# A change to a kernel

A Trainium2 kernel in Tile for eight cores. Each change is traced through the code before it is run; then its result is given, and at the end why.

## The inputs

From the reference program:

~~~python
kernel_name = 'mk_adaln_d2_jaxref_r8_2eeb36'
~~~

The reference program's inputs, by name, type and shape, before any split over the cores:

~~~text
L0_attn_x: bfloat16 [16, 512, 128]
L0_attn_Wq: bfloat16 [128, 512]
L0_attn_Wk: bfloat16 [128, 512]
L0_attn_Wv: bfloat16 [128, 512]
L0_attn_Wout: bfloat16 [512, 128]
L0_attn_bout: bfloat16 [128]
L0_ffn_w_gate: bfloat16 [128, 8]
L0_ffn_w_expert: bfloat16 [128, 128]
L0_ffn_b_expert: bfloat16 [128]
L0_c: bfloat16 [16, 128]
L0_wmod: bfloat16 [128, 768]
L1_attn_Wq: bfloat16 [128, 128]
L1_attn_Wk: bfloat16 [128, 128]
L1_attn_Wv: bfloat16 [128, 128]
L1_attn_bias_table: bfloat16 [255, 16]
L1_attn_ln_gamma: bfloat16 [128]
L1_attn_ln_beta: bfloat16 [128]
L1_ffn_w_router: bfloat16 [128, 8]
L1_ffn_w_gating: bfloat16 [128, 8]
L1_ffn_w_gate: bfloat16 [8, 128, 512]
L1_ffn_w_up: bfloat16 [8, 128, 512]
L1_ffn_w_down: bfloat16 [8, 512, 128]
L1_c: bfloat16 [16, 128]
L1_wmod: bfloat16 [128, 768]
~~~

## The kernel

This version passes the check below. Parts that the changes do not touch are left out, as marked.

~~~python
import numpy as np
import ml_dtypes
import concourse.bass as bass
import concourse.tile as tile
from concourse import mybir
F32 = mybir.dt.float32
BF = mybir.dt.bfloat16
AF = mybir.ActivationFunctionType
OP = mybir.AluOpType
AX = mybir.AxisListType
GROUP = [list(range(8))]
def input_shard_spec():
    return {}
def _consts():
    ident = np.eye(128, dtype=np.float32)
    ustrict = np.triu(np.ones((128, 128), np.float32), 1)
    ones = np.ones((128, 128), np.float32)
    e0 = np.zeros((128, 128), np.float32)
    e0[0, :] = 1.0
    anti = ident[::-1].copy()
    return np.concatenate([ident, ustrict, ones, e0, anti], axis=1).astype(ml_dtypes.bfloat16)
# ... lines 22 to 24 left out
        out[p, (p // 8) % 4] = 1.0
    out[:, 4:12] = 8.0 - np.arange(8)[None, :]
    out[:, 12:16] = -0.5
    return out
def cols(k):
    return slice(256 * (k // 2) + k % 2, 256 * (k // 2) + 256, 2)
# ... lines 31 to 51 stand in the diff
    def sb(self, shape, dt, name, pool=None):
# ... lines 53 to 58 stand in the diff
        return self.pp.tile(list(shape), dt, name="st", tag="st", bufs=3)
    def dma(self, out, in_, eng=None):
        return (eng or self.nc.sync).dma_start(out=out, in_=in_)
    def setup(self):
        nc, ins, v, g = self.nc, self.ins, self.nc.vector, self.nc.gpsimd
# ... lines 64 to 69 stand in the diff
        dma(cst[:], cw[:, :], nc.scalar)
        self.ident, self.ustrict, self.ones, self.e0, self.anti = (cst[:, i * 128:(i + 1) * 128] for i in range(5))
        self.wmod = [sb([128, 768], BF, f"wmod{l}") for l in range(2)]
        dma(self.wmod[0][:, 0:256], ins["L0_wmod"][:, 0:256], nc.scalar)
        pid = self.pid = nc.sync.partition_id()
        self.x0 = []
        def loadx(s):
            x0 = sb([128, 4, 128], BF, f"x0_{s}")
            src = ins["L0_attn_x"][:, :, :][bass.ds(pid + 8 * s, 1), :, :]
            dma(x0[:].rearrange("p (kk j) d -> p kk (j d)", j=2), src.rearrange("o (kk p j) d -> (o p) kk (j d)", kk=2, j=2))
            self.x0.append(x0)
        def load(name, shape, src, eng=None):
            t = sb(shape, BF, name)
            dma(t[:], src, eng)
            return t
        loadx(0)
        cc = sb([128, 4], BF, "cc")
        for l in range(2):
            src = ins[f"L{l}_c"][:, :].rearrange("(s r) d -> r d s", s=2)[bass.ds(pid, 1), :, :]
            dma(cc[:, 2 * l:2 * l + 2], src.rearrange("o d s -> (o d) s"))
        self.wq = load("wq", [128, 512], ins["L0_attn_Wq"][:, :], nc.scalar)
        self.wk = load("wk", [128, 512], ins["L0_attn_Wk"][:, :], nc.scalar)
        self.wv = load("wv", [128, 512], ins["L0_attn_Wv"][:, :])
        loadx(1)
        dma(self.wmod[0][:, 256:768], ins["L0_wmod"][:, 256:768])
        dma(self.wmod[1][:], ins["L1_wmod"][:, :])
        cw32 = nc.inline_tensor(_consts32(), name="cst_f32")
        c32 = sb([128, 16], F32, "c32")
        dma(c32[:], cw32[:, :])
        self.hmask = c32[:, 0:4]
        self.erank = c32[:, 4:12]
        rm = nc.inline_tensor(np.tril(np.ones((8, 8), np.float32), -1).reshape(8, 1, 8), name="rmask_t")
        self.rmask = sb([128, 8], F32, "rmask")
        dma(self.rmask[:], rm[:, :, :][bass.ds(pid, 1), :, :].rearrange("o a r -> (o a) r").to_broadcast([128, 8]))
        self.wout = load("wout", [128, 4, 128], ins["L0_attn_Wout"][:, :].rearrange("(c p) d -> p c d", p=128))
        self.wg0 = load("wg0", [128, 8], ins["L0_ffn_w_gate"][:, :])
        self.we0 = load("we0", [128, 128], ins["L0_ffn_w_expert"][:, :])
        def loadrow(name, n=128):
            t = sb([128, n], BF, name + "_r")
            dma(t[:], ins[name][:].unsqueeze(0).to_broadcast([128, n]))
# ... lines 110 to 112 left out
        self.w1 = {n: load(f"w1{n}", [128, 128], ins[f"L1_attn_W{n}"][:, :]) for n in "qkv"}
        tab = self.tab = sb([128, 2, 16], BF, "tab")
        g.memset(tab[:], 0.0)
        bt = ins["L1_attn_bias_table"]
        dma(tab[:, 0, :], bt[0:128, :])
        dma(tab[0:127, 1, :], bt[128:255, :])
# ... lines 119 to 121 left out
        dma(wr[:, 0:8], ins["L1_ffn_w_router"][:, :])
        dma(wr[:, 8:16], ins["L1_ffn_w_gating"][:, :])
        self.wr = wr
        self.tbrow = sb([128, 16], BF, "tbrow")
        dma(self.tbrow[:], bt[254:255, :].to_broadcast([128, 16]))
        e1 = sb([128, 4], F32, "sc_e")
        nc.scalar.activation(e1[:], cc[:], AF.Exp, scale=-1.0)
        v.tensor_scalar(e1[:], e1[:], 1.0, None, OP.add)
        v.reciprocal(e1[:], e1[:])
        self.sc = sb([128, 4], BF, "sc")
        v.tensor_tensor(self.sc[:], cc[:], e1[:], OP.mult)
        self.modP = [sb([128, 6, 2], F32, f"modP{l}") for l in range(2)]
# ... lines 134 to 140 stand in the diff
        nc, v = self.nc, self.nc.vector
        ps = self.mm([128, 6, 2])
        for i in range(a, b):
            nc.tensor.matmul(ps[:, i, :], lhsT=self.wmod[l][:, i * 128:(i + 1) * 128], rhs=self.sc[:, 2 * l:2 * l + 2], start=True, stop=True)
        m = self.modP[l]
        v.tensor_copy(m[:, a:b, :], ps[:, a:b, :])
        for i in (1, 4):
            if a <= i < b:
                v.tensor_scalar(m[:, i, :], m[:, i, :], 1.0, None, OP.add)
    def setup2(self):
        nc, ins, v, g = self.nc, self.ins, self.nc.vector, self.nc.gpsimd
        sb, dma, sc = self.sb, self.dma, self.sc
# ... lines 153 to 156 left out
        for s in range(2):
            t = sb([128, 4, 16, 9], BF, f"vaug1_{s}")
            g.memset(t[:, :, :, 8:9], 1.0)
            self.vaug1.append(t)
        self.gbP = sb([128, 2], F32, "gbP")
        self.clamp(self.gbP[:], self.modP[1][:, 5, :], [128, 2], "gbPt")
        self.woutG, self.weG, self.bias0, self.bias1, self.gg, self.gbeta = [], [], [], [], [], []
        for s in range(2):
            ps = self.mm([128, 3, 128])
            for i, (l, idx) in enumerate(((0, 2), (0, 5), (1, 2))):
                nc.tensor.matmul(ps[:, i, :], lhsT=sc[:, 2 * l + s:2 * l + s + 1].to_broadcast([128, 128]), rhs=self.wmod[l][:, idx * 128:(idx + 1) * 128], start=True, stop=True)
            raw = self.tmp([128, 3, 128], F32, "gBr")
            v.tensor_copy(raw[:], ps[:])
            yield
            gB = self.tmp([128, 3, 128], F32, "gB", 2)
            self.clamp(gB[:], raw[:], [128, 3, 128], "gBt")
            yield
            wo = sb([128, 4, 128], BF, f"woutG{s}")
            g.tensor_tensor(wo[:], self.wout[:], gB[:, 0, :].unsqueeze(1).to_broadcast([128, 4, 128]), OP.mult)
            b0 = sb([128, 128], BF, f"bias0{s}")
            g.tensor_tensor(b0[:], self.bout[:], gB[:, 0, :], OP.mult)
# ... lines 178 to 181 left out
            gg = sb([128, 128], F32, f"gg{s}")
# ... lines 183 to 192 left out
        self.w1T = {}
# ... lines 194 to 203 left out
        ps = self.mm([16, 2, 128], BF)
        for i in range(2):
            nc.tensor.transpose(ps[:, i, :], self.tab[:, i, :], self.ident)
# ... lines 207 to 213 left out
        dma(extd[:, :], ext[:])
        TB = sb([128, 16, 384], BF, "TB")
        ed = extd[:, :]
        dma(TB[:], bass.AP(ed.tensor, 0, [[1, 128], [512, 16], [1, 384]]))
        self.TB = TB
        t254p = sb([128, 4, 4, 8], BF, "t254p")
        g.tensor_copy(t254p[:], self.tbrow[:].rearrange("p (b s) -> p s b", s=4).unsqueeze(3).to_broadcast([128, 4, 4, 8]))
        self.t254p = t254p
        yield
    def clamp(self, out, in_, shape, name):
        v = self.nc.vector
        a = self.tmp(shape, F32, name + "a")
        b = self.tmp(shape, F32, name + "b")
        v.tensor_scalar(a[:], in_, 0.0, 2.0, OP.is_ge, OP.mult)
        v.scalar_tensor_tensor(b[:], in_, -1.0, in_, OP.mult, OP.max)
        v.tensor_scalar(b[:], b[:], 0.25, None, OP.max)
        v.scalar_tensor_tensor(out, a[:], -1.0, b[:], OP.add, OP.mult)
    def load_late(self, after):
        ins = self.ins
        E = mybir.EngineType
        for name, shape, src in (
            ("wg", [128, 8, 512], ins["L1_ffn_w_gate"][:, :, :].rearrange("e h f -> h e f")),
            ("wu", [128, 8, 512], ins["L1_ffn_w_up"][:, :, :].rearrange("e h f -> h e f")),
            ("wd", [128, 8, 4, 128], ins["L1_ffn_w_down"][:, :, :].rearrange("e (c p) h -> p e c h", p=128)),
        ):
            t = self.sb(shape, BF, name)
            d = self.dma(t[:], src)
            self.after(d, after)
# ... lines 242 to 282 stand in the diff
                ps = self.mm([128, 512])
                nc.tensor.matmul(ps[:], lhsT=w[:, m * 128:(m + 1) * 128], rhs=hT[:], start=True, stop=True)
                if s == 0 and m == 0 and w is self.wk:
                    nc.scalar.copy(t[:, m, :], ps[:])
                else:
                    v.tensor_copy(t[:, m, :], ps[:])
                yield
        yield from qk(0)
        for c in range(4):
            ps = self.mm([128, 512])
            nc.tensor.matmul(ps[:], lhsT=hT[:, c * 128:(c + 1) * 128], rhs=self.wv[:], start=True, stop=True)
            v.tensor_copy(self.vaug0[s][:, c, :, 0:64], ps[:].rearrange("p (h d) -> p h d", h=8))
            yield
        for m in range(1, 4):
            yield from qk(m)
    def l0_attn(self, s):
# ... lines 299 to 305 stand in the diff
            if i < 16:
                m, c = i // 4, i % 4
# ... lines 308 to 316 stand in the diff
                P = Ps.pop(i - 2)
                if c == 0:
                    acc = self.st()
                for a in range(2):
                    for k in range(4):
                        nc.tensor.matmul(acc[:, a, k * 65:k * 65 + 65], lhsT=P[:, a, cols(k)], rhs=va[:, c, 2 * m + a, :], start=(c == 0 and k == 0), stop=(c == 3), skip_group_check=True)
                if c == 3:
                    raw = self.tmp([128, 2, 4, 65], F32, "raw", 2)
                    v.tensor_copy(raw[:].rearrange("p a k d -> p a (k d)"), acc[:, :, 0:260])
                    v.reciprocal(rec[:, 2 * m:2 * m + 2, :], raw[:, :, :, 64])
                    g = nc.gpsimd if m < 3 else v
                    for a in range(2):
                        g.tensor_tensor(on[:, :, m * 128 + a * 64:m * 128 + a * 64 + 64], raw[:, a, :, 0:64], rec[:, 2 * m + a, :].unsqueeze(2).to_broadcast([128, 4, 64]), OP.mult)
            yield
# ... lines 331 to 354 stand in the diff
        for k in range(4):
            nc.tensor.matmul(ps[:, k, :], lhsT=hT[:, cols(k)], rhs=self.wg0[:], start=True, stop=True)
        sb = lambda sh, dt, n: self.sb(sh, dt, f"{n}_{s}")
        bc = lambda t: t.unsqueeze(2).to_broadcast([128, 4, 8])
        mx = sb([128, 4], F32, "r_mx")
        v.tensor_reduce(mx[:], ps[:], AX.X, OP.max)
        lm = sb([128, 4, 8], F32, "r_lm")
        v.tensor_tensor(lm[:], ps[:], bc(mx[:]), OP.subtract)
        ex = sb([128, 4, 8], F32, "r_ex")
# ... lines 364 to 387 stand in the diff
            nc.tensor.matmul(pl[:, kk:kk + 2, :], lhsT=self.ustrict, rhs=mask[:, k:k + 1, :].to_broadcast([128, 2, 8]), start=(k == 0), stop=False, skip_group_check=True)
        for k in range(2):
            nc.tensor.matmul(pl[:, 2:4, :], lhsT=self.ones, rhs=mask[:, k:k + 1, :].to_broadcast([128, 2, 8]), start=False, stop=False, skip_group_check=True)
# ... lines 391 to 416 stand in the diff
        ps = self.mm([128, 4, 128])
        for k in range(4):
            nc.tensor.matmul(ps[:, k, :], lhsT=self.h2T[s][:, cols(k)], rhs=self.weG[s][:], start=True, stop=False)
            nc.tensor.matmul(ps[:, k, :], lhsT=self.e0, rhs=self.bias1[s][:], start=False, stop=True)
        x2 = sb([128, 4, 128], F32, "x2")
# ... lines 422 to 470 stand in the diff
        scale = 128 ** -0.5
# ... lines 472 to 490 stand in the diff
                half, s2, c = units[i - 1]
                ss = 2 * half + s2
                P2 = Ps.pop(i - 1)
# ... lines 494 to 501 stand in the diff
            yield
        self.o1[s] = o1
    def l1_post(self, s):
        nc, v, g = self.nc, self.nc.vector, self.nc.gpsimd
# ... lines 506 to 524 stand in the diff
            nc.tensor.matmul(ps[:, k].rearrange("p a e -> p (a e)"), lhsT=hT[:, cols(k)], rhs=self.wr[:], start=True, stop=True)
        mx = sb([128, 4, 2], F32, "f_mx")
        v.tensor_reduce(mx[:], ps[:], AX.X, OP.max)
        lm = sb([128, 4, 2, 8], F32, "f_lm")
        v.tensor_tensor(lm[:], ps[:], mx[:].unsqueeze(3).to_broadcast([128, 4, 2, 8]), OP.subtract)
        er = sb([128, 2, 4, 8], F32, "f_er")
# ... lines 531 to 537 stand in the diff
        v.tensor_tensor(p[:], er[:, 0], er[:, 1], OP.mult)
        sp_ = sb([128, 4], F32, "f_sp")
        v.tensor_reduce(sp_[:], p[:], AX.X, OP.add)
        q = sb([128, 4], F32, "f_q")
        v.tensor_tensor(q[:], sr[:, 0], sr[:, 1], OP.mult)
        v.scalar_tensor_tensor(sp_[:], q[:], 1e-9, sp_[:], OP.mult, OP.add)
# ... lines 544 to 550 stand in the diff
        cwT = sb([8, 512], BF, "f_cwT")
        v.tensor_copy(cwT[:].rearrange("e (kk p j) -> e kk j p", kk=2, j=2), pc[:].rearrange("e (kk j) p -> e kk j p", j=2))
        cd = nc.dram_tensor(f"cwd{s}", [1, 4096], BF)
# ... lines 554 to 616 stand in the diff
~~~

## The check

Each version is built for the chip and then run in the instruction-level simulator with its race detector on. The run must end, and the outputs must be finite and agree with the reference within bounds. A version can fail by a data race, a semaphore race, a deadlock, NaN or inf, wrong values, a read of memory that it has not written, or a refusal by the build. The simulator fills memory that was never written with NaN and refuses most reads of bytes that still belong to an earlier tile. Tile gives a tile its slot at its first write; tiles of one tag take their slots in the order in which the code first writes them, while other ready work may be reordered; a deadlock over slots is found when the kernel is built. The race detector takes semaphore waits and drains, with what follows from them, as order. Queue order serves between TensorE's matmuls and transposes, except in the row-tile case below; on another engine it does not order a compute instruction's write after an earlier compute instruction's read, whatever the distance. It also counts as data races, when nothing orders them, two engines on one PSUM bank and 32-partition quadrant, reads included; two matmuls from different row tiles of one tiling mode into one bank and quadrant; and two Pool instructions in which different Q7 cores both read or both write the same 16 partitions, the cores being counted from each operand's start partition. A wait on an engine's compute instruction covers its earlier compute instructions. Most reads of SBUF or PSUM bytes last written under another tensor's name are refused, padding included.

## Change 1, to the kernel above

~~~diff
--- before.py
+++ after.py
@@ -31,21 +31,28 @@
 def chain(*gens):
     for g in gens:
         yield from g
-def merge(main, side, ratio=3, tc=None):
-    def step():
-        if tc is None:
-            return next(side, main) is main
-        with tc.high_priority():
-            return next(side, main) is main
+def merge(tc, main, *sides):
+    live = [[g, n, hp] for g, n, hp in sides]
+    def step(x):
+        if x[2]:
+            with tc.high_priority():
+                return next(x[0], main) is main
+        return next(x[0], main) is main
     for _ in main:
-        if side is not None:
-            for _ in range(ratio):
-                if step():
-                    side = None
+        for x in list(live):
+            for _ in range(x[1]):
+                if step(x):
+                    live.remove(x)
                     break
-    while side is not None:
-        if step():
-            side = None
+    while live:
+        for x in list(live):
+            for _ in range(x[1]):
+                if step(x):
+                    live.remove(x)
+                    break
+def wait(n):
+    for _ in range(n):
+        yield
 class Kern:
     def __init__(self, tc, ins, out):
         self.tc, self.nc, self.ins, self.out = tc, tc.nc, ins, out
@@ -53,6 +60,8 @@
         return (pool or self.sp).tile(shape, dt, name=name)
     def tmp(self, shape, dt, tag, bufs=1):
         return self.wp.tile(shape, dt, name=tag, tag=tag, bufs=bufs)
+    def b4(self):
+        return self.wp.tile([128, 2080], BF, name="b4", tag="b4", bufs=9)
     def mm(self, shape, dt=F32):
         return self.pp.tile(shape, dt, name="mm", tag="mm", bufs=2)
     def st(self, shape=(128, 2, 512), dt=F32):
@@ -64,6 +73,11 @@
         sb, dma = self.sb, self.dma
         self.mhalf = sb([128, 4], F32, "mhalf")
         g.memset(self.mhalf[:], -0.5)
+        warm = sb([128, 512], BF, "warm")
+        v.memset(warm[:], 0.0)
+        wps = self.mm([128, 512])
+        for _ in range(12):
+            nc.tensor.matmul(wps[:], lhsT=warm[:, 0:128], rhs=warm[:], start=True, stop=True)
         nc.scalar.preload_act_table_set("exp_and_others")
         cw = nc.inline_tensor(_consts(), name="cst_bf")
         cst = sb([128, 640], BF, "cst")
@@ -134,7 +148,7 @@
         self.modcols(0, 0, 2)
         self.vaug0, self.vaug1 = [], []
         for s in range(2):
-            t = sb([128, 4, 8, 65], BF, f"vaug0_{s}")
+            t = self.b4()[:].rearrange("p (c h d) -> p c h d", c=4, h=8)
             g.memset(t[:, :, :, 64:65], 1.0)
             self.vaug0.append(t)
     def modcols(self, l, a, b):
@@ -242,41 +256,47 @@
             setattr(self, name, t)
     def after(self, a, b):
         self.tc.add_manual_dep(a.ins, b.ins.name, mybir.DependencyInfo(mybir.DependencyClass.NoSync, mybir.DependencyReason.DATA), reason="order")
-    def normalize(self, xt, name):
-        nc, v = self.nc, self.nc.vector
+    def normalize(self, xt, name, first=None):
+        nc, v, g = self.nc, self.nc.vector, self.nc.gpsimd
         st = self.sb([128, 4, 6], F32, name + "_st")
         mv = self.sb([128, 4, 2], F32, name + "_mv")
-        for k in range(4):
-            v.bn_stats(st[:, k, :], xt[:, k, :])
-        yield
-        for k in range(4):
-            v.bn_aggr(mv[:, k, :], st[:, k, :])
         rs = self.sb([128, 4], F32, name + "_rs")
-        g = nc.gpsimd
-        g.tensor_scalar(rs[:], mv[:, :, 1], 1e-5, None, OP.add)
-        g.tensor_tensor(rs[:], rs[:], self.mhalf, OP.pow)
-        yield
+        for z in range(2):
+            ks = slice(2 * z, 2 * z + 2)
+            for k in (2 * z, 2 * z + 1):
+                i = v.bn_stats(st[:, k, :], xt[:, k, :])
+                if first is not None:
+                    self.after(i, first)
+            for k in (2 * z, 2 * z + 1):
+                v.bn_aggr(mv[:, k, :], st[:, k, :])
+            g.tensor_scalar(rs[:, ks], mv[:, ks, 1], 1e-5, None, OP.add)
+            g.tensor_tensor(rs[:, ks], rs[:, ks], self.mhalf[:, 0:2], OP.pow)
         return rs, mv
-    def ln_mod_T(self, xt, l, s, which, name):
+    def ln_mod_T(self, xt, l, s, which, name, first=None, lat=4, on_act=False):
         nc, v = self.nc, self.nc.vector
-        rs, mv = yield from self.normalize(xt, name)
+        rs, mv = self.normalize(xt, name, first)
         xn = self.tmp([128, 4, 128], BF, "xn", 2)
         for k in range(4):
             v.tensor_scalar(xn[:, k, :], xt[:, k, :], mv[:, k, 0:1], rs[:, k:k + 1], OP.subtract, OP.mult)
-        yield
-        ps = self.mm([128, 4, 128], BF)
-        for k in range(4):
-            nc.tensor.transpose(ps[:, k, :], xn[:, k, :], self.ident)
+        yield from wait(lat)
         hT = self.sb([128, 512], BF, name + "_hT")
         m = self.modP[l]
-        v.tensor_scalar(hT[:].rearrange("d (kk p j) -> d kk j p", kk=2, j=2), ps[:].rearrange("d (kk j) p -> d kk j p", j=2), m[:, 3 * which + 1, s:s + 1], m[:, 3 * which, s:s + 1], OP.mult, OP.add)
-        yield
+        sc, sh = m[:, 3 * which + 1, s:s + 1], m[:, 3 * which, s:s + 1]
+        for kk in range(2):
+            ps = self.mm([128, 2, 128], BF)
+            for j in range(2):
+                nc.tensor.transpose(ps[:, j, :], xn[:, 2 * kk + j, :], self.ident)
+            o = hT[:, 256 * kk:256 * kk + 256].rearrange("d (p j) -> d j p", j=2)
+            if on_act and kk == 1:
+                nc.scalar.activation(o, ps[:], AF.Identity, bias=sh, scale=sc)
+            else:
+                v.tensor_scalar(o, ps[:], sc, sh, OP.mult, OP.add)
+            yield
         return hT
     def l0_pre(self, s):
         nc, v = self.nc, self.nc.vector
-        hT = yield from self.ln_mod_T(self.x0[s], 0, s, 0, f"l0a{s}")
-        qT = self.tmp([128, 4, 512], BF, "qk", 4)
-        kT = self.tmp([128, 4, 512], BF, "qk", 4)
+        hT = yield from self.ln_mod_T(self.x0[s], 0, s, 0, f"l0a{s}", self.first_exp if s else None, 4 if s else 0)
+        qT, kT = (self.b4()[:, 0:2048].rearrange("p (m t) -> p m t", m=4) for _ in range(2))
         self.q0[s], self.k0[s] = qT, kT
         def qk(m):
             for w, t in ((self.wq, qT), (self.wk, kT)):
@@ -299,7 +319,7 @@
         nc, v = self.nc, self.nc.vector
         qT, kT, va = self.q0[s], self.k0[s], self.vaug0[s]
         rec = self.rec[:, s, 0:32].rearrange("p (h k) -> p h k", k=4)
-        on = self.tmp([128, 4, 512], BF, "on0", 2)
+        on = self.b4()[:, 0:2048].rearrange("p (k f) -> p k f", k=4)
         self.on[s] = on
         Ps, acc = {}, None
         for i in range(18):
@@ -308,9 +328,9 @@
                 st = self.st()
                 for a in range(2):
                     nc.tensor.matmul(st[:, a, :], lhsT=kT[64 * a:64 * a + 64, m, c * 128:(c + 1) * 128], rhs=qT[64 * a:64 * a + 64, m, :], start=True, stop=True)
-                P = Ps[i] = self.wp.tile([128, 2, 512], BF, name="P", tag="P", bufs=6)
+                P = Ps[i] = self.wp.tile([128, 2, 512], BF, name="P", tag="P", bufs=7)
                 e = nc.scalar.activation(P[:], st[:], AF.Exp, scale=0.125)
-                if not hasattr(self, "first_exp"):
+                if self.first_exp is None:
                     self.first_exp = e
             if i >= 2:
                 m, c = (i - 2) // 4, (i - 2) % 4
@@ -331,24 +351,28 @@
     def l0_post(self, s):
         nc, v = self.nc, self.nc.vector
         on = self.on[s]
-        oT = self.tmp([128, 4, 4, 128], BF, "oT0")
+        oT = self.b4()[:, 0:2048].rearrange("p (m k t) -> p m k t", m=4, k=4)
         for m in range(4):
+            if m == 3:
+                yield from wait(2)
             ps = self.mm([128, 4, 128], BF)
             for k in range(4):
                 nc.tensor.transpose(ps[:, k, :], on[:, k, m * 128:(m + 1) * 128], self.ident)
             v.tensor_copy(oT[:, m, :, :], ps[:])
-            yield
-        ps = self.mm([128, 4, 128])
-        for k in range(4):
-            for m in range(4):
-                nc.tensor.matmul(ps[:, k, :], lhsT=oT[:, m, k, :], rhs=self.woutG[s][:, m, :], start=(m == 0), stop=False)
-            nc.tensor.matmul(ps[:, k, :], lhsT=self.e0, rhs=self.bias0[s][:], start=False, stop=True)
+            if m % 2:
+                yield
         x1 = self.sb([128, 4, 128], F32, f"x1_{s}")
-        v.tensor_tensor(x1[:], ps[:], self.x0[s][:], OP.add)
+        for z in range(2):
+            ps = self.mm([128, 2, 128])
+            for k in range(2):
+                for m in range(4):
+                    nc.tensor.matmul(ps[:, k, :], lhsT=oT[:, m, 2 * z + k, :], rhs=self.woutG[s][:, m, :], start=(m == 0), stop=False)
+                nc.tensor.matmul(ps[:, k, :], lhsT=self.e0, rhs=self.bias0[s][:], start=False, stop=True)
+            v.tensor_tensor(x1[:, 2 * z:2 * z + 2, :], ps[:], self.x0[s][:, 2 * z:2 * z + 2, :], OP.add)
         self.x1[s] = x1
         yield
     def l0_route(self, s):
-        nc, v = self.nc, self.nc.vector
+        nc, v, g = self.nc, self.nc.vector, self.nc.gpsimd
         hT = yield from self.ln_mod_T(self.x1[s], 0, s, 1, f"l0b{s}")
         self.h2T[s] = hT
         ps = self.mm([128, 4, 8])
@@ -364,24 +388,21 @@
         nc.scalar.activation(ex[:], lm[:], AF.Exp)
         sc = sb([128, 4, 8], F32, "r_sc")
         v.scalar_tensor_tensor(sc[:], lm[:], 0.0, self.erank.unsqueeze(1).to_broadcast([128, 4, 8]), OP.is_ge, OP.mult)
-        v.tensor_reduce(mx[:], sc[:], AX.X, OP.max)
+        m2 = sb([128, 4], F32, "r_m2")
+        v.tensor_reduce(m2[:], sc[:], AX.X, OP.max)
         mask = sb([128, 4, 8], BF, "r_mask")
-        v.tensor_tensor(mask[:], sc[:], bc(mx[:]), OP.is_equal)
-        pc = self.mm([128, 8])
-        for k in range(4):
-            nc.tensor.matmul(pc[:], lhsT=self.ones, rhs=mask[:, k, :], start=(k == 0), stop=(k == 3))
-        yield
+        v.tensor_tensor(mask[:], sc[:], bc(m2[:]), OP.is_equal)
+        yield from wait(2)
+        pc = self.mm([128, 5, 8])
+        for k in range(4):
+            nc.tensor.matmul(pc[:, 4, :], lhsT=self.ones, rhs=mask[:, k, :], start=(k == 0), stop=(k == 3))
         cnt = sb([128, 8], F32, "r_cnt")
-        v.tensor_copy(cnt[:], pc[:])
+        v.tensor_copy(cnt[:], pc[:, 4, :])
         every = sb([128, 8, 8], F32, "r_every")
         with self.tc.collective(replica_groups=GROUP, shared_outs=[every[:]], sems=1) as cc:
             (recv,) = cc.sems
             inc = cc.remote_dma_broadcast_einops(every[:], cnt[:], remote_sem=recv, repeat="R p f -> S p R f")
             cc.wait_inc(recv, inc, acquire=[every[:]])
-        yield
-        gate = sb([128, 4], F32, "r_gate")
-        v.tensor_reduce(gate[:], ex[:], AX.X, OP.add)
-        v.reciprocal(gate[:], gate[:])
         pl = self.mm([128, 4, 8])
         for k in range(4):
             kk = 2 * (k // 2)
@@ -391,26 +412,30 @@
             nc.tensor.matmul(pl[:, 2 * k + 1, :], lhsT=self.ident, rhs=mask[:, 2 * k, :], start=False, stop=(k == 1), skip_group_check=True)
         loc = sb([128, 4, 8], F32, "r_loc")
         v.tensor_copy(loc[:], pl[:])
+        gate = sb([128, 4], F32, "r_gate")
+        v.tensor_reduce(gate[:], ex[:], AX.X, OP.add)
+        v.reciprocal(gate[:], gate[:])
         self.route[s] = (mask, gate, loc, every)
+        yield
     def l0_ffn(self, s):
-        nc, v = self.nc, self.nc.vector
+        nc, v, g = self.nc, self.nc.vector, self.nc.gpsimd
         mask, gate, loc, every = self.route[s]
         sb = lambda sh, dt, n: self.sb(sh, dt, f"{n}_{s}")
         part = sb([128, 8, 8], F32, "r_part")
-        v.tensor_tensor(part[:], every[:], self.rmask[:].unsqueeze(2).to_broadcast([128, 8, 8]), OP.mult)
-        yield
+        g.tensor_tensor(part[:], every[:], self.rmask[:].unsqueeze(2).to_broadcast([128, 8, 8]), OP.mult)
+        if s == 0:
+            self.every0 = every
+        else:
+            g.tensor_tensor(part[:], part[:], self.every0[:], OP.add)
         off = sb([128, 8], F32, "r_off")
-        v.tensor_reduce(off[:], part[:].rearrange("p r e -> p e r"), AX.X, OP.add)
-        if s == 0:
-            tot = sb([128, 8], F32, "r_tot")
-            v.tensor_reduce(tot[:], every[:].rearrange("p r e -> p e r"), AX.X, OP.add)
-            self.tot0 = tot
-        else:
-            v.tensor_tensor(off[:], off[:], self.tot0[:], OP.add)
+        h4, h2 = sb([128, 4, 8], F32, "r_h4"), sb([128, 2, 8], F32, "r_h2")
+        g.tensor_tensor(h4[:], part[:, 0:4, :], part[:, 4:8, :], OP.add)
+        g.tensor_tensor(h2[:], h4[:, 0:2, :], h4[:, 2:4, :], OP.add)
+        g.tensor_tensor(off[:], h2[:, 0, :], h2[:, 1, :], OP.add)
+        yield from wait(2)
         v.tensor_tensor(loc[:], loc[:], off[:].unsqueeze(1).to_broadcast([128, 4, 8]), OP.add)
         kp = sb([128, 4, 8], F32, "r_kp")
         v.scalar_tensor_tensor(kp[:], loc[:], 99.5, mask[:], OP.is_lt, OP.mult)
-        yield
         fac = sb([128, 4], F32, "r_fac")
         v.tensor_reduce(fac[:], kp[:], AX.X, OP.add)
         v.tensor_tensor(fac[:], fac[:], gate[:], OP.mult)
@@ -422,49 +447,61 @@
         for k in range(4):
             v.scalar_tensor_tensor(x2[:, k, :], ps[:, k, :], fac[:, k:k + 1], self.x1[s][:, k, :], OP.mult, OP.add)
         self.x2[s] = x2
+        yield
     def l1_pre(self, s):
         nc, v, g = self.nc, self.nc.vector, self.nc.gpsimd
-        hT = yield from self.ln_mod_T(self.x2[s], 1, s, 0, f"l1a{s}")
+        hT = yield from self.ln_mod_T(self.x2[s], 1, s, 0, f"l1a{s}", None, 5, s == 0)
         q1 = self.sb([128, 512], BF, f"q1_{s}")
         k1 = self.sb([128, 512], BF, f"k1_{s}")
-        for n, t in (("q", q1), ("k", k1)):
-            ps = self.mm([128, 512])
-            nc.tensor.matmul(ps[:], lhsT=self.w1T[n][:], rhs=hT[:], start=True, stop=True)
-            v.tensor_copy(t[:], ps[:])
-        yield
-        km = self.tmp([128, 4, 512], BF, "qk", 4)
-        for i in range(4):
-            v.tensor_scalar(km[:, i, :], k1[:], self.hmask[:, i:i + 1], None, OP.mult)
+        km = self.b4()[:, 0:2048].rearrange("p (m t) -> p m t", m=4)
+        ps = self.mm([128, 512])
+        nc.tensor.matmul(ps[:], lhsT=self.w1T["q"][:], rhs=hT[:], start=True, stop=True)
+        v.tensor_copy(q1[:], ps[:])
+        ps = self.mm([128, 512])
+        nc.tensor.matmul(ps[:], lhsT=self.w1T["k"][:], rhs=hT[:], start=True, stop=True)
+        if s == 0:
+            nc.scalar.activation(km[:, 0, :], ps[:], AF.Copy, scale=self.hmask[:, 0:1])
+        else:
+            v.tensor_scalar(km[:, 0, :], ps[:], self.hmask[:, 0:1], None, OP.mult)
+        v.tensor_copy(k1[:], ps[:])
+        for i in range(1, 4):
+            g.tensor_scalar(km[:, i, :], k1[:], self.hmask[:, i:i + 1], None, OP.mult)
+        yield
         ps = self.mm([128, 4, 128])
         for c in range(4):
             nc.tensor.matmul(ps[:, c, :], lhsT=hT[:, c * 128:(c + 1) * 128], rhs=self.w1T["v"][:], start=True, stop=True)
         va = self.vaug1[s]
         v.tensor_copy(va[:].rearrange("p c h d -> p (c h) d")[:, :, 0:8], ps[:].rearrange("p c (h d) -> p (c h) d", d=8))
-        yield
+        x2b = self.sb([128, 4, 128], F32, f"x2b_{s}")
+        g.tensor_tensor(x2b[:], self.x2[s][:], self.gbeta[s][:].unsqueeze(1).to_broadcast([128, 4, 128]), OP.add)
+        bv = self.sb([128, 4, 128], BF, f"bv_{s}")
+        self.l1[s] = (q1, km, va, bv, x2b)
+    def l1_bias(self, s):
+        nc, v, g = self.nc, self.nc.vector, self.nc.gpsimd
+        q1, km, va, bv, x2b = self.l1[s]
         v254 = self.sb([128, 4, 128], BF, f"v254_{s}")
         for c in range(4):
             g.tensor_tensor(v254[:, c, :].rearrange("p (h d) -> p h d", d=8), va[:, c, :, 0:8], self.t254p[:].rearrange("p s b d -> p (s b) d"), OP.mult)
+        yield from wait(2)
         pr = self.mm([128, 2, 16, 8])
         for i in range(2):
             nc.tensor.matmul(pr[:, i], lhsT=self.anti, rhs=va[:, 2 + i, :, 0:8], start=True, stop=True)
         vr = self.sb([128, 2, 16, 8], BF, f"vr_{s}")
         v.tensor_copy(vr[:], pr[:])
-        yield
+        yield from wait(2)
         pb = self.mm([128, 4, 128])
         for c in range(4):
             nc.tensor.matmul(pb[:], lhsT=self.ones, rhs=v254[:, c:c + 1, :].to_broadcast([128, 4, 128]), start=(c == 0), stop=False, skip_group_check=True)
+        yield
         for c, u0 in ((3, 0), (2, 128)):
             for j in range(2):
                 for hp in range(16):
                     h = 4 * (hp % 4) + hp // 4
                     nc.tensor.matmul(pb[:, j, hp * 8:hp * 8 + 8], lhsT=self.TB[:, h, u0 + j:u0 + 256:2], rhs=vr[:, c - 2, hp, :], start=False, stop=(c == 2 and j == 1 and hp == 15), skip_group_check=True)
-        yield
-        bv = self.sb([128, 4, 128], BF, f"bv_{s}")
+                    if hp == 7:
+                        yield
+                yield
         v.tensor_copy(bv[:], pb[:])
-        yield
-        x2b = self.sb([128, 4, 128], F32, f"x2b_{s}")
-        g.tensor_tensor(x2b[:], self.x2[s][:], self.gbeta[s][:].unsqueeze(1).to_broadcast([128, 4, 128]), OP.add)
-        self.l1[s] = (q1, km, va, bv, x2b)
     def l1_attn(self, s):
         nc, v, g = self.nc, self.nc.vector, self.nc.gpsimd
         q1, km, va, bv, x2b = self.l1[s]
@@ -472,19 +509,17 @@
         o1 = self.tmp([128, 4, 128], F32, "o1", 2)
         rec = self.rec[:, s, 32:96].rearrange("p (z k h) -> p z k h", z=2, k=4)
         units = [(half, s2, c) for half in range(2) for s2 in range(2) for c in range(4)]
-        Ps, last, acc = {}, {}, None
+        Ps, acc = {}, None
         for i in range(17):
             if i < 16:
                 half, s2, c = units[i]
                 ss = 2 * half + s2
                 sts = [self.st() for _ in range(2)]
                 for b in range(4):
-                    mmi = nc.tensor.matmul(sts[b // 2][:, b % 2, :], lhsT=km[32 * b:32 * b + 32, ss, c * 128:(c + 1) * 128], rhs=q1[32 * b:32 * b + 32, :], start=True, stop=True)
-                    if i >= 2:
-                        self.after(mmi, last[i - 2])
+                    nc.tensor.matmul(sts[b // 2][:, b % 2, :], lhsT=km[32 * b:32 * b + 32, ss, c * 128:(c + 1) * 128], rhs=q1[32 * b:32 * b + 32, :], start=True, stop=True)
                 Ps[i] = []
                 for bp in range(2):
-                    P = self.wp.tile([128, 2, 512], BF, name="P", tag="P", bufs=6)
+                    P = self.wp.tile([128, 2, 512], BF, name="P", tag="P", bufs=7)
                     self.last_exp = nc.scalar.activation(P[:], sts[bp][:], AF.Exp, scale=scale)
                     Ps[i].append(P)
             if i >= 1:
@@ -494,8 +529,10 @@
                 if s2 == 0 and c == 0:
                     acc = self.mm([128, 4, 8, 9])
                 for b in range(4):
+                    if b == 2:
+                        yield
                     for k in range(4):
-                        last[i - 1] = nc.tensor.matmul(acc[:, k, s2 * 4 + b, :], lhsT=P2[b // 2][:, b % 2, cols(k)], rhs=va[:, c, ss * 4 + b, :], start=(s2 == 0 and c == 0 and b == 0 and k == 0), stop=(s2 == 1 and c == 3 and b == 3), skip_group_check=True)
+                        nc.tensor.matmul(acc[:, k, s2 * 4 + b, :], lhsT=P2[b // 2][:, b % 2, cols(k)], rhs=va[:, c, ss * 4 + b, :], start=(s2 == 0 and c == 0 and b == 0 and k == 0), stop=(s2 == 1 and c == 3 and b == 3), skip_group_check=True)
                 if s2 == 1 and c == 3:
                     v.reciprocal(rec[:, half], acc[:, :, :, 8])
                     v.tensor_tensor(o1[:, :, half * 64:half * 64 + 64].rearrange("p k (h d) -> p k h d", d=8), acc[:, :, :, 0:8], rec[:, half].unsqueeze(3).to_broadcast([128, 4, 8, 8]), OP.mult)
@@ -506,19 +543,20 @@
         q1, km, va, bv, x2b = self.l1[s]
         o1 = self.o1[s]
         v.tensor_tensor(o1[:], o1[:], bv[:], OP.add)
-        rs, mv = yield from self.normalize(o1, f"l1n{s}")
+        rs, mv = self.normalize(o1, f"l1n{s}")
         on = self.tmp([128, 4, 128], F32, "o1n")
         for k in range(4):
             v.tensor_scalar(on[:, k, :].rearrange("p (b s d) -> p s b d", b=4, s=4), o1[:, k, :].rearrange("p (s b d) -> p s b d", b=4, s=4), mv[:, k, 0:1], rs[:, k:k + 1], OP.subtract, OP.mult)
-        yield
-        t = self.tmp([128, 4, 128], F32, "o1t")
-        g.tensor_tensor(t[:], on[:], self.gg[s][:].unsqueeze(1).to_broadcast([128, 4, 128]), OP.mult)
         x3 = self.sb([128, 4, 128], F32, f"x3_{s}")
-        g.tensor_tensor(x3[:], t[:], x2b[:], OP.add)
+        for k in range(4):
+            e = g if k % 2 else v
+            e.tensor_tensor(on[:, k, :], on[:, k, :], self.gg[s][:], OP.mult)
+            e.tensor_tensor(x3[:, k, :], on[:, k, :], x2b[:, k, :], OP.add)
         self.x3[s] = x3
+        yield from wait(4)
     def ffn_pre(self, s):
         nc, v, g = self.nc, self.nc.vector, self.nc.gpsimd
-        hT = yield from self.ln_mod_T(self.x3[s], 1, s, 1, f"l1b{s}")
+        hT = yield from self.ln_mod_T(self.x3[s], 1, s, 1, f"l1b{s}", None, 5)
         sb = lambda sh, dt, n: self.sb(sh, dt, f"{n}_{s}")
         ps = self.mm([128, 4, 2, 8])
         for k in range(4):
@@ -531,7 +569,6 @@
         nc.scalar.activation(er[:, 0], lm[:, :, 0, :], AF.Exp)
         e = nc.scalar.activation(er[:, 1], lm[:, :, 1, :], AF.Exp, scale=10.0)
         self.last_sm = e
-        yield
         sr = sb([128, 2, 4], F32, "f_sr")
         v.tensor_reduce(sr[:], er[:], AX.X, OP.add)
         p = sb([128, 4, 8], F32, "f_p")
@@ -544,7 +581,7 @@
         v.reciprocal(sp_[:], sp_[:])
         cw = sb([128, 4, 8], BF, "f_cw")
         v.tensor_tensor(cw[:], p[:], sp_[:].unsqueeze(2).to_broadcast([128, 4, 8]), OP.mult)
-        yield
+        yield from wait(4)
         pc = self.mm([8, 4, 128], BF)
         for k in range(4):
             nc.tensor.transpose(pc[:, k, :], cw[:, k, :], self.ident)
@@ -554,63 +591,138 @@
         self.dma(cd[:, :].rearrange("o (e t) -> (o e) t", e=8), cwT[:])
         cb = self.tmp([128, 8, 512], BF, "big")
         self.dma(cb[:].rearrange("p e t -> p (e t)"), cd[:, :].to_broadcast([128, 4096]))
-        yield
-        xs = sb([128, 8, 512], BF, "f_xs")
+        self.ffn_in[s] = (hT, xs := sb([128, 8, 512], BF, "f_xs"))
+        yield from wait(6)
         for e_ in range(8):
-            g.tensor_tensor(xs[:, e_, :], cb[:, e_, :], hT[:], OP.mult)
-        self.ffn_in[s] = (hT, xs)
+            yield
+            (v if e_ % 3 == 2 else g).tensor_tensor(xs[:, e_, :], cb[:, e_, :], hT[:], OP.mult)
+    def u_pre(self, s):
+        nc, v = self.nc, self.nc.vector
+        hT, xs = self.ffn_in[s]
+        for e in range(8):
+            ut = self.b4()[:, 0:2048].rearrange("p (f t) -> p f t", f=4)
+            for f in range(4):
+                u = self.mm([128, 512])
+                nc.tensor.matmul(u[:], lhsT=self.wu[:, e, f * 128:(f + 1) * 128], rhs=xs[:, e, :], start=True, stop=True)
+                v.tensor_copy(ut[:, f, :], u[:])
+                self.ut[s, e, f] = ut
+                yield
+    def out_part(self, s, kk, acc, n):
+        nc, v = self.nc, self.nc.vector
+        w = 256 * n
+        fo = self.tmp([128, w], BF, f"fo{n}")
+        v.tensor_scalar(fo[:], acc, self.gbP[:, s:s + 1], None, OP.mult)
+        yield
+        ps = self.mm([128, 2 * n, 128], BF)
+        for k in range(2 * n):
+            nc.tensor.transpose(ps[:, k, :], fo[:, cols(k)], self.ident)
+        y = self.tmp([128, w], BF, f"y{n}")
+        v.tensor_tensor(y[:].rearrange("p (k d) -> p k d", d=128), ps[:], self.x3[s][:, 2 * kk:2 * kk + 2 * n, :], OP.add)
+        ev = self.tmp([128, 8, w], BF, "big" if n == 2 else "ev")
+        with self.tc.collective(replica_groups=GROUP, shared_outs=[ev[:]], sems=1) as cc:
+            (recv,) = cc.sems
+            inc = cc.remote_dma_broadcast_einops(ev[:], y[:], remote_sem=recv, repeat="R p f -> S p R f")
+            cc.wait_inc(recv, inc, acquire=[ev[:]])
+        for z in range(2):
+            for i in range(n):
+                r = 256 * (kk + i)
+                o = self.out[8 * s + 4 * z:8 * s + 4 * z + 4, r:r + 256, :].rearrange("r (p j) d -> p r (j d)", j=2)
+                self.dma(o, ev[:, 4 * z:4 * z + 4, 256 * i:256 * i + 256], (nc.sync, nc.scalar)[z if kk == 1 else 0])
+        yield
+    def silu(self, sg, gp):
+        i = self.nc.scalar.activation(sg[:], gp[:], AF.Silu)
+        for d in (self.last_exp, self.last_sm):
+            self.after(i, d)
     def ffn(self, s):
         nc, v, g = self.nc, self.nc.vector, self.nc.gpsimd
         hT, xs = self.ffn_in[s]
         acc = self.st()
+        pend = []
+        hs = {}
+        def down(e, fp):
+            hh = hs.pop((e, fp))
+            for a in range(2):
+                f = 2 * fp + a
+                nc.tensor.matmul(acc[:, 0, :], lhsT=self.wd[:, e, f, :], rhs=hh[:, a, :], start=(e == 0 and f == 0), stop=(e == 7 and f == 3))
         for e in range(8):
             for fp in range(2):
                 gp = self.st()
                 for a in range(2):
                     f = 2 * fp + a
                     nc.tensor.matmul(gp[:, a, :], lhsT=self.wg[:, e, f * 128:(f + 1) * 128], rhs=hT[:], start=True, stop=True)
-                sg = self.wp.tile([128, 2, 512], BF, name="sg", tag="sg", bufs=3)
-                i = nc.scalar.activation(sg[:], gp[:], AF.Silu)
-                for d in (self.last_exp, self.last_sm):
-                    self.tc.add_manual_dep(i.ins, d.ins.name, mybir.DependencyInfo(mybir.DependencyClass.NoSync, mybir.DependencyReason.DATA), reason="order")
-                for a in range(2):
-                    f = 2 * fp + a
-                    u = self.mm([128, 512])
-                    nc.tensor.matmul(u[:], lhsT=self.wu[:, e, f * 128:(f + 1) * 128], rhs=xs[:, e, :], start=True, stop=True)
-                    hh = self.wp.tile([128, 512], BF, name="hh", tag="hh", bufs=3)
-                    v.tensor_tensor(hh[:], u[:], sg[:, a, :], OP.mult)
-                    nc.tensor.matmul(acc[:, 0, :], lhsT=self.wd[:, e, f, :], rhs=hh[:], start=(e == 0 and f == 0), stop=(e == 7 and f == 3))
+                sg = self.wp.tile([128, 2, 512], BF, name="P", tag="P", bufs=7)
+                self.silu(sg, gp)
+                hh = self.wp.tile([128, 2, 512], BF, name="P", tag="P", bufs=7)
+                if (s, e, 2 * fp + 1) in self.ut:
+                    v.tensor_tensor(hh[:], self.ut[s, e, 2 * fp][:, 2 * fp:2 * fp + 2, :], sg[:], OP.mult)
+                else:
+                    for a in range(2):
+                        f = 2 * fp + a
+                        u = self.mm([128, 512])
+                        nc.tensor.matmul(u[:], lhsT=self.wu[:, e, f * 128:(f + 1) * 128], rhs=xs[:, e, :], start=True, stop=True)
+                        v.tensor_tensor(hh[:, a, :], u[:], sg[:, a, :], OP.mult)
+                hs[e, fp] = hh
+                pend.append((e, fp))
+                if len(pend) > 2:
+                    down(*pend.pop(0))
                 yield
-        fo = self.sb([128, 512], BF, f"fo_{s}")
-        v.tensor_scalar(fo[:], acc[:, 0, :], self.gbP[:, s:s + 1], None, OP.mult)
-        ps = self.mm([128, 4, 128], BF)
-        for k in range(4):
-            nc.tensor.transpose(ps[:, k, :], fo[:, cols(k)], self.ident)
-        y = self.sb([128, 512], BF, f"y_{s}")
-        v.tensor_tensor(y[:].rearrange("p (k d) -> p k d", k=4), ps[:], self.x3[s][:], OP.add)
-        ev = self.tmp([128, 8, 512], BF, "big")
-        with self.tc.collective(replica_groups=GROUP, shared_outs=[ev[:]], sems=1) as cc:
-            (recv,) = cc.sems
-            inc = cc.remote_dma_broadcast_einops(ev[:], y[:], remote_sem=recv, repeat="R p f -> S p R f")
-            cc.wait_inc(recv, inc, acquire=[ev[:]])
-        for kk in range(2):
-            o = self.out[8 * s:8 * s + 8, 256 * kk:256 * kk + 256, :].rearrange("r (p j) d -> p r (j d)", j=2)
-            self.dma(o, ev[:, :, 256 * kk:256 * kk + 256], (nc.sync, nc.scalar)[kk])
+        for p in pend:
+            down(*p)
+            yield
+        self.fin[s] = self.out_part(s, 0, acc[:, 0, :], 2)
+    def ffn_half(self, s, kk):
+        nc, v = self.nc, self.nc.vector
+        hT, xs = self.ffn_in[s]
+        tk = slice(256 * kk, 256 * kk + 256)
+        acc = self.st()
+        hs = {}
+        def down(e):
+            for f in range(4):
+                nc.tensor.matmul(acc[:, 0, 0:256], lhsT=self.wd[:, e, f, :], rhs=hs[e][:, f, :], start=(e == 0 and f == 0), stop=(e == 7 and f == 3))
+        for e in range(8):
+            gp = self.st([128, 4, 256])
+            for f in range(4):
+                nc.tensor.matmul(gp[:, f, :], lhsT=self.wg[:, e, f * 128:(f + 1) * 128], rhs=hT[:, tk], start=True, stop=True)
+            sg = self.wp.tile([128, 4, 256], BF, name="P", tag="P", bufs=7)
+            self.silu(sg, gp)
+            hs[e] = hh = self.wp.tile([128, 4, 256], BF, name="P", tag="P", bufs=7)
+            for a in range(2):
+                u = self.mm([128, 2, 256])
+                for f in range(2):
+                    ff = 2 * a + f
+                    nc.tensor.matmul(u[:, f, :], lhsT=self.wu[:, e, ff * 128:(ff + 1) * 128], rhs=xs[:, e, tk], start=True, stop=True)
+                v.tensor_tensor(hh[:, 2 * a:2 * a + 2, :], u[:], sg[:, 2 * a:2 * a + 2, :], OP.mult)
+                yield
+            if e >= 2:
+                down(e - 2)
+        down(6)
+        down(7)
+        yield
+        self.fin[s, kk] = self.out_part(s, kk, acc[:, 0, 0:256], 1)
     def run(self):
         tc = self.tc
         with tc.sbuf_pool(name="sp", bufs=1) as self.sp, tc.sbuf_pool(name="wp", bufs=1) as self.wp, tc.psum_pool(name="pp", bufs=1) as self.pp:
             self.x1, self.x2, self.x3, self.h2T, self.route, self.l1, self.ffn_in, self.on, self.o1, self.q0, self.k0 = ({} for _ in range(11))
             self.rec = self.sb([128, 2, 96], F32, "rec")
-            self.setup()
-            pre = self.l0_pre(0)
-            for _ in range(8):
-                next(pre)
-            merge(self.l0_attn(0), chain(pre, self.l0_pre(1), self.setup2()), 2)
-            self.load_late(self.first_exp)
-            merge(self.l0_attn(1), chain(self.l0_post(0), self.l0_route(0), self.l0_ffn(0), self.l1_pre(0)), 2, tc)
-            merge(self.l1_attn(0), chain(self.l0_post(1), self.l0_route(1), self.l0_ffn(1), self.l1_pre(1)), 2, tc)
-            merge(self.l1_attn(1), chain(self.l1_post(0), self.ffn_pre(0)), 2, tc)
-            merge(self.ffn(0), chain(self.l1_post(1), self.ffn_pre(1)), 2, tc)
-            merge(self.ffn(1), None)
+            self.first_exp = None
+            self.ut, self.fin = {}, {}
+            with tc.manual_schedule(engines={mybir.EngineType.PE}):
+                self.body()
+    def body(self):
+        tc = self.tc
+        self.setup()
+        pre = self.l0_pre(0)
+        for _ in range(8):
+            next(pre)
+        merge(tc, self.l0_attn(0), (chain(pre, self.l0_pre(1), self.setup2()), 2, False))
+        self.load_late(self.first_exp)
+        merge(tc, self.l0_attn(1), (chain(self.l0_post(0), self.l0_route(0), self.l0_ffn(0), self.l1_pre(0)), 1, True))
+        merge(tc, self.l1_attn(0), (chain(self.l0_post(1), self.l0_route(1), self.l0_ffn(1), self.l1_pre(1)), 1, True), (self.l1_bias(0), 1, False))
+        merge(tc, self.l1_attn(1), (chain(self.l1_bias(1), self.l1_post(0), self.ffn_pre(0), self.u_pre(0)), 1, True))
+        merge(tc, self.ffn(0), (chain(self.l1_post(1), self.ffn_pre(1)), 1, True))
+        merge(tc, self.ffn_half(1, 0), (self.fin[0], 1, True))
+        merge(tc, self.ffn_half(1, 1), (self.fin[1, 0], 1, True))
+        for _ in self.fin[1, 1]:
+            pass
 def kernel(tc, ins, outs):
     Kern(tc, ins, outs[0]).run()
~~~

### Trace

1. Hunks in order.
   - `merge` takes several sides and runs them in turn after each main step; `wait(n)` adds empty yields.
   - `b4`: one SBUF tag, 9 slots of 2080 bf16, for vaug0, q/k, on, oT, km and `ut`.
   - `setup`: warm-up matmuls into one `mm` tile.
   - `normalize` is a plain function working by halves; `ln_mod_T` gains `lat` and uses two `mm` tiles in sequence.
   - `P`: 7 slots, now also for `sg` and `hh`.
   - `l0_post`, `l0_route`, `l0_ffn`: regrouped, with some work on gpsimd.
   - `l1_pre` loses its bias part, which becomes `l1_bias` with `pb` in `mm`.
   - `l1_attn`: `last` edges dropped, one yield added inside each unit.
   - `l1_post`, `ffn_pre`: regrouped, some products split between gpsimd and vector.
   - New: `u_pre`, `out_part`, `ffn_half`.
   - `run` wraps `body` in `manual_schedule(engines={PE})`.

2. PSUM capacity. `mm` has `bufs=2`, one 2 KiB bank each; `st` has 3 slots of 4 KiB, two banks each. 2 + 6 = 8 banks, the whole PSUM of the Trainium skill's PSUM page. The shape `[128, 4, 256]` F32 is also 4 KiB, so `st` does not grow. A third open `mm` tile has nowhere to go.

3. Is `b4` overrun? First writes: vaug0 (2), q/k of s=0 (2), q/k of s=1 (2), on(0), on(1), oT(0): nine. km(0) is tenth and can take a slot of l0_attn(0)'s data, whose readers come earlier. During `u_pre`, km(1) and eight `ut` tiles make exactly nine, and the readers of the older tiles lie earlier. Each view reads only 0:2048, or for vaug0 all 2080 after the memset of column 64 and the copy of 0:64. The count closes at the limit.

4. Does s=0 start with written data? `next(pre)` runs 8 times: with `lat` 0, two yields for kk, two for `qk(0)`, four for the V chunks. vaug0[0] and m=0 of q and k are complete before `l0_attn(0)`.

5. Operands of the moved work. `g.tensor_scalar(km...)` reads `k1` in SBUF, not PSUM. `g.tensor_tensor(part...)` reads `every` and `rmask`, both SBUF. `nc.scalar.activation(km[:, 0, :], ps[:], AF.Copy, ...)` reads PSUM on ScalarE, which the PSUM page permits. `every0` is set in `l0_ffn(0)` before s=1 reads it. No operand fault.

6. Does `P` block? In `ffn`, at most three pending `hh`, plus the current `sg` and `hh`, stay within 7. In `ffn_half`, hh(e-2), hh(e-1), hh(e) and sg(e) are four. It closes.

7. Does `mm` block with three generators in `merge(tc, self.l1_attn(0), (chain(...), 1, True), (self.l1_bias(0), 1, False))`? Number the rounds k: main step M_k, then A_k of the chain, then B_k of the bias.
   Main: i=0 has one yield, every later i has two. So M1 is i=0, and M2 opens `acc = self.mm([128, 4, 8, 9])` at i=1. Units 0..7 end at i=8, second half, M17, where reciprocal and multiply read `acc`. One `mm` slot is held from M2 to M17, and again from M18 to M33 for half 1.

8. Bias side. B1 and B2 are the first `wait(2)`. B3 does `pr` and `vr`, and `vr`'s copy frees `pr`; B3 and B4 are the second wait. B5 makes `pb` and issues four `ones` matmuls. Then two (c, u0) × two j × two yields each are B6..B13, the last `TB` matmul being in B13. B14 runs `v.tensor_copy(bv[:], pb[:])`. So `pb` holds the second slot from B5 to B14.

9. Chain side.
   - A1: m=0 and 1 of `l0_post(1)`.
   - A2: m=2 and the first wait yield; A3: the second; A4: m=3.
   - A5: the projection, two `mm` tiles in sequence. `pb` is not open yet, since B5 follows A5, so the one free slot serves them.
   - A6..A9: `l0_route(1)` runs `normalize` and `xn`, then four yields of `lat=4`; no `mm`.
   - A10: `ps = self.mm([128, 2, 128], BF)` and two transposes.
   At A10, `acc` is open (M2..M17) and `pb` is open (B5..B14). This is the third `mm` tile on two slots.

10. Can either slot be freed before A10's transpose? `pb` is freed by `bv`'s copy, which needs the matmuls of B10..B13. `acc` is freed after the matmuls of M11..M17. All of these are TensorE instructions written after A10's transpose. With a free scheduler they could go first, as other ready work may be reordered. But `body` runs under `tc.manual_schedule(engines={mybir.EngineType.PE})`, which by its name and argument holds TensorE to the written order. Then the transpose waits for a slot, the slot waits for a later matmul, and that matmul stands behind the transpose: a cycle. `high_priority` around A moves it no later. A11, A12 and A14 want `mm` in the same window, so one round's shift would not clear it. The Trainium skill does not say how `manual_schedule` acts; the name and the placing carry that step.

11. Is it the same elsewhere? In `l1_attn(1)` the bias is inside the chain, so `acc` and `pb` are the only two `mm` tiles until the copy. In the ffn phases `mm` tiles are short-lived. `st`: in `ffn_half` the previous acc is read by `out_part`'s first step after the first main yield, and `gp` tiles are freed by `silu`, so three slots suffice. Only the first `l1_attn` merge shows the cycle.

12. Weighing. Slots of `b4`, `P` and `st` close, and operands are legal. The `mm` count reaches three on two slots at round 10 of `l1_attn(0)`, with both releases behind the blocked TensorE instruction. It does not depend on timing, and a slot cycle is found at the build, ahead of any value or race. The forecast is a deadlock, with doubt only about how strictly `manual_schedule` keeps the order.

Verdict before the run: it deadlocks (chance of passing: 17 in 100).

### Result

The version deadlocked.

~~~text
concourse.bass_interp.DeadlockException: Deadlock detected!
Tile mm_1359 (needed by I-1360, InstMatmult from kernel.py::288) is waiting for a slot of tag 'mm' (without tag= or offset=, a tile's tag is its name) of pool 'pp' (bufs=2); all of that tag's slots are held by mm_1146, mm_1231.
If the tiles on a line above must be live at the same time, raise bufs= for their tag or give some of them another tag.
Core 0, ins I-1361, InstMatmult from kernel.py::288 deadlocked waiting for instruction I-1360, InstMatmult from kernel.py::288 to start in instruction I-1361
Core 0, ins I-1362, InstTensorScalarPtr from kernel.py::293 deadlocked waiting for instruction I-1360, InstMatmult from kernel.py::288 to complete in instruction I-1362
Core 0, ins I-1362, InstTensorScalarPtr from kernel.py::293 deadlocked waiting for instruction I-1361, InstMatmult from kernel.py::288 to complete in instruction I-1362
Core 0, ins I-1363, InstMatmult from kernel.py::500 deadlocked waiting for instruction I-1361, InstMatmult from kernel.py::288 to start in instruction I-1363
Core 0, ins I-1364, InstMatmult from kernel.py::500 deadlocked waiting for instruction I-1363, InstMatmult from kernel.py::500 to start in instruction I-1364
Core 0, ins I-1365, InstMatmult from kernel.py::500 deadlocked waiting for instruction I-1363, InstMatmult from kernel.py::500 to start in instruction I-1365
Core 0, ins I-1366, InstMatmult from kernel.py::500 deadlocked waiting for instruction I-1365, InstMatmult
~~~

## Trying a fix

Step 10 found this fault: mm_1359, the transpose tile needed by I-1360 at kernel.py::288, waits while mm_1146 and mm_1231, its `acc` and `pb`, hold both slots. The long-lived `pb` needs another slot; `st` has three, and a unit of `l1_attn` opens two.

~~~diff
--- before.py
+++ after.py
@@ -490,5 +490,5 @@
         v.tensor_copy(vr[:], pr[:])
         yield from wait(2)
-        pb = self.mm([128, 4, 128])
+        pb = self.st([128, 4, 128])
         for c in range(4):
             nc.tensor.matmul(pb[:], lhsT=self.ones, rhs=v254[:, c:c + 1, :].to_broadcast([128, 4, 128]), start=(c == 0), stop=False, skip_group_check=True)
~~~

With `pb` in `st`, `mm` holds only `acc` and one short-lived tile, whose readers need no later matmul. `pb` fills one bank of a two-bank slot, so PSUM stays at eight banks. The two remaining `st` slots serve each pair of score tiles, freed by earlier exponentials. The cycle is closed for both samples; the remaining risk is a race or wrong values in the later FFN phases, which the deadlock hid. Chance of passing: 70 in 100.

The patched version passed the check.

The passing run confirms that moving `pb` from `mm` to `st` removes the slot cycle, and that nothing hidden behind it fails the check; the patched version was not run on a chip. The patch cures the fault for the check and keeps the interleaving. It gives up the spare `st` slot while `pb` is open. Another place to mend is the two `yield`s inside the `TB` loops of `l1_bias`, over which `pb` stays open. The one at `hp == 7` would have to go: with it left, the last `TB` matmuls come in B10, still after A10.

## Why change 1 failed

The deciding rule is that a tag's slots bound the tiles open at once, and that a release which needs a later instruction of an engine held to written order cannot come first. The two slots of `mm` come from the code; the held TensorE order comes from `manual_schedule(engines={mybir.EngineType.PE})` and is borne out by the message.

The kernel before also yielded with `pb` open, but the bias part then stood in the single chain, so no third `mm` tile was requested meanwhile.

On a chip. The build stops while the instructions are being ordered, so no program exists and nothing reaches a chip.

The trace in hindsight. The forecast was right, and by the real cause: steps 7 to 10 decided it, and their recount of rounds holds.

Step 6 is false in "at most three pending `hh`, plus the current `sg` and `hh`": `pend` reaches three only with the current `hh` included, so the peak is two pending, one `sg` and one `hh`, four of 7.

Step 10 rested on a guess, that `manual_schedule` keeps TensorE in written order. The message bears it out, since I-1363 waits for I-1361 to start. The patched version, which changes only the tag that `pb` uses, passed.

To carry over. When generators are interleaved and one engine's order is fixed, list for each round the tiles of a tag still open across a `yield`. If they fill `bufs`, a further request by that engine deadlocks when their releases need later instructions of that engine.
